# A change to a kernel

A Trainium2 kernel in raw Bass. Each change is traced through the code before it is run; then its result is given, and at the end why.

## The inputs

The reference program's inputs, by name, type and shape:

~~~text
x: float32 [6250, 256]
src: int32 [100000]
dst: int32 [100000]
edge_weight1: float32 [100000, 1]
L0_gnn_mW1: float32 [513, 256]
L0_gnn_mb1: float32 [256]
L0_gnn_ln_g: float32 [256]
L0_gnn_ln_b: float32 [256]
L0_gnn_mW2: float32 [256, 256]
L0_gnn_mb2: float32 [256]
L0_gnn_uW1: float32 [512, 256]
L0_gnn_ub1: float32 [256]
L0_gnn_uW2: float32 [256, 256]
L0_gnn_ub2: float32 [256]
L0_ffn_router_w: float32 [8, 256]
L0_ffn_w1: float32 [8, 256, 256]
L0_ffn_b1: float32 [8, 256]
L0_ffn_w2: float32 [8, 256, 256]
L0_ffn_b2: float32 [8, 256]
~~~

## The kernel

This version passes the check below. Parts that the changes do not touch are left out, as marked.

~~~python
from contextlib import ExitStack
import numpy as np
import concourse.bass as bass
from concourse import mybir
from concourse.alu_op_type import AluOpType as ALU
f32, bf16, i32 = mybir.dt.float32, mybir.dt.bfloat16, mybir.dt.int32
i16 = mybir.dt.int16
ACT = mybir.ActivationFunctionType
AX = mybir.AxisListType
P = 128
N, D, E, X = 6250, 256, 100000, 8
KC = D // P
NB = 125
BK = N // NB
EC = E // NB
CQ = 4
CF = 2 * CQ
GC = 50
NG = EC // GC
SB = 10
NS = GC // SB
# ... lines 22 to 26 left out
G = ((E + NG * BK * (CQ - 1)) // CQ + BK * (CT - 1)) // CT
PAIRS = -(-G // 2)
TB = 4
TAILS = -(-PAIRS // TB)
TR = 2 * TB
TP = TAILS
# ... lines 33 to 52 left out
NP2 = BK // 2
K2 = 2
XT = 2 * -(-(K2 * N + X * (P - 1)) // (2 * P))
XW = D + 1
XD = 8
assert XT + 16 <= P
class Step:
    def __init__(self, it, unroll, c):
        self.it, self.unroll, self.c = it, unroll, c
    def __sub__(self, lag):
        return Step(self.it, self.unroll, self.c - lag)
    def __add__(self, lead):
        return Step(self.it, self.unroll, self.c + lead)
    def of(self, scale=1, add=0):
        const = scale * self.c + add
        return const if isinstance(self.it, int) else self.it * (scale * self.unroll) + const
    def per(self, d, scale=1, add=0):
        const = scale * (self.c // d) + add
        return const if isinstance(self.it, int) else self.it * (scale * self.unroll // d) + const
    def mod(self, k):
        return self.c % k
    def within(self, n):
        return not isinstance(self.it, int) or 0 <= self.c < n
def pipeline(eng, n, depth, unroll, step, enter=None, peel=1):
    first = max(peel, -(-depth // unroll))
    last = (n - 1) // unroll
    assert last > first
    for b in range(first):
        if enter:
            enter(b)
        for c in range(unroll):
            step(Step(0, unroll, b * unroll + c))
    with eng.Fori(0, last - first) as it:
        if enter:
            enter(it + first)
        for c in range(unroll):
            step(Step(it, unroll, first * unroll + c))
    for m in range(last * unroll, n + depth):
        if enter and m % unroll == 0:
            enter(m // unroll)
        step(Step(0, unroll, m))
def wait(eng, sem, value):
    if isinstance(value, int) and value <= 0:
        return
    eng.wait_ge(sem, value)
# ... lines 98 to 101 left out
def gnn_moe_kernel(nc, x, src, dst, edge_w, mW1, mb1, ln_g, ln_b, mW2, mb2, uW1, ub1, uW2, ub2,
                   router_w, w1, b1, w2, b2, out):
    ctx = ExitStack()
    with ctx:
        def sb(name, shape, dt=f32):
            return ctx.enter_context(nc.sbuf_tensor(name, shape, dt))
        def sem(name):
            return ctx.enter_context(nc.semaphore(name))
        ctx.enter_context(nc.allow_non_contiguous_dma(reason="small vectors laid along partitions"))
# ... lines 111 to 117 stand in the diff
        srcd = nc.dram_tensor("tile_sources", (1, G * P), bf16).ap()
        wtd = nc.dram_tensor("tile_weights", (3, G * P), bf16).ap()
        tabd = nc.dram_tensor("tile_blocks", (2, P, TABP), i32).ap()
        ablk = sb("ablk", [P, BK, 3, D], bf16)
        agg = sb("agg", [P, BK, D])
        rec = sb("rec", [P, G, 2])
# ... lines 124 to 128 left out
        ident = sb("ident", [P, P])
# ... lines 130 to 134 left out
        ps = ctx.enter_context(nc.psum_tensor("ps", [P, 8, 512], f32))
# ... lines 136 to 144 left out
        e = slice(0, NB)
# ... lines 146 to 155 left out
        nch, lc, before, delta, step_of, lcp, fresh = [chunks() for _ in range(7)]
# ... lines 157 to 171 left out
        onesh = cut(P // 2, dt=bf16)
# ... lines 173 to 183 left out
        W1ab = cut(KC * 2 * D, "p (k n) -> p k n", k=KC)
        mb1b = cut(D)
        atmp = mb1b
        lng = cut(KC)
        lnb = cut(KC)
        late = at[0]
        w1c = cut(D)
        wcp = cut(3 * D // 2, "p (k n) -> p k n", dt=bf16, k=3)
        uout = work[:, late:late + KC * 2 * NB].rearrange("p (k u n) -> p k u n", k=KC, u=2)
        mbp = cut(D // 2, dt=bf16)
        uW1h = cut(KC * D, "p (k n) -> p k n", k=KC)
# ... lines 195 to 208 left out
        prods = prod.rearrange("p r c b -> p (r c b)")
# ... lines 210 to 252 left out
        sorted_ps = sem("columns_sorted")
        staged = sem("chunks_staged")
# ... lines 255 to 262 left out
        cols_tr = sem("columns_turned")
        rel_copied = sem("rel_copied")
# ... lines 265 to 276 left out
        hn_tr = sem("hn_tr")
        hnT_ready = sem("hnT_ready")
        ab_ready = sem("ab_ready")
        b_copied = sem("ab_copied")
        c2_ready = sem("second_part")
        c3_ready = sem("third_part")
        a_taken = sem("a_taken")
        b_stored = sem("b_stored")
# ... lines 285 to 292 stand in the diff
                sp.dma_start(srci[e], src.rearrange("(p c) -> p c", p=NB)).then_inc(src_in, 16)
                sp.dma_start(dsti[e], dst.rearrange("(p c) -> p c", p=NB)).then_inc(edges_in, 16)
                sp.dma_start(dwt[e], edge_w.rearrange("(p c) o -> p (c o)", p=NB)).then_inc(edges_in, 16)
                sp.wait_ge(zeros_set, 1)
                zeros = rec[0:TP, :, :].rearrange("p g f -> p (g f)")[:, 0:CT * CF * TR // 2]
                for k in range(2):
                    for p in TPARTS:
                        sp.dma_start(recd[k * (CH // 2):(k + 1) * (CH // 2), :].rearrange("(t r) f -> t (r f)", t=TP)[p],
                                     zeros[p]).then_inc(zeros_out, 16)
                xv = x.rearrange("(t p) f -> p t f", p=NB)
                for t in range(0, BK, 10):
                    for p in PARTS:
                        sp.dma_start(agg[p, t:t + 10, :], xv[p, t:t + 10, :]).then_inc(x_in, 16)
                for h in range(2):
                    sp.dma_start(W1ab[:, :, h * D:(h + 1) * D],
# ... lines 308 to 314 left out
                sp.dma_start(uW1h, uW1[0:D, :].rearrange("(k p) n -> p k n", p=P)).then_inc(u_in, 16)
# ... lines 316 to 320 left out
                sp.dma_start(ablk[NB:P, :, :, :].rearrange("p b k n -> p b (k n)"), row).then_inc(wcol_in, 16)
                sp.wait_ge(blk_ready, 2)
                sp.dma_start(tabd.rearrange("h p k -> p h k"), tblki).then_inc(blk_out, 16)
                def stores(t):
                    sp.wait_ge(b_copied, 2 * (t + 1))
                    for p in PARTS:
                        sp.dma_start(dstd[t * NB + p.start:t * NB + p.stop, :], agg[p, t, :]).then_inc(b_stored, 16)
# ... lines 328 to 340 stand in the diff
                sp.wait_ge(pads_set, 2)
                tabline = tabd.rearrange("h p k -> h (p k)")
                sp.dma_start(tabrow[:, PADT:PADT + P * TABP], tabline[0:1]).then_inc(blk_in, 16)
                sp.dma_start(tabdve[:, PADD:PADD + P * TABP], tabline[1:2]).then_inc(blk_in, 16)
                for k in range(4):
                    sp.wait_ge(rows_ready, k + 1)
# ... lines 347 to 354 stand in the diff
            @block.gpsimd
            def _(pool):
                nc.gpsimd.memset(rec[:, :, :], 0.0).then_inc(zeros_set, 1)
                nc.gpsimd.iota(iota_f[:, :], pattern=[[1, P]], base=0, channel_multiplier=0,
                               allow_small_or_imprecise_dtypes=True).then_inc(consts, 1)
                nc.gpsimd.memset(onesf, 1.0).then_inc(consts, 1)
                nc.gpsimd.memset(ident[:, :], 0.0).then_inc(consts, 1)
                nc.gpsimd.memset(onesh, 1.0).then_inc(consts, 1)
# ... lines 363 to 365 left out
                nc.gpsimd.iota(pidn[:, :], pattern=[[1, 1]], base=0, channel_multiplier=1,
                               allow_small_or_imprecise_dtypes=True).then_inc(consts, 1)
                nc.gpsimd.iota(gidx, pattern=[[1, TABP]], base=0, channel_multiplier=TABP,
                               allow_small_or_imprecise_dtypes=True).then_inc(consts, 1)
                nc.gpsimd.iota(jj, pattern=[[0, NG], [P, KQ]], base=0, channel_multiplier=1,
                               allow_small_or_imprecise_dtypes=True).then_inc(consts, 1)
                nc.gpsimd.iota(spare, pattern=[[SPARE, NG]], base=CH, channel_multiplier=0,
                               allow_small_or_imprecise_dtypes=True).then_inc(consts, 1)
                pool.wait_ge(consts, 11)
                nc.gpsimd.affine_select(out=ident[:, :], in_=ident[:, :], compare_op=ALU.not_equal, fill=1.0,
                                        base=0, pattern=[[-1, P]], channel_multiplier=1).then_inc(consts, 1)
                nc.gpsimd.affine_select(out=tri, in_=onesf, compare_op=ALU.is_gt, fill=0.0,
                                        base=0, pattern=[[1, P]], channel_multiplier=-1).then_inc(consts, 1)
# ... lines 379 to 385 left out
                o, h = slice(0, 1), slice(0, 65)
                after(nc.gpsimd.tensor_copy(wcp[o, 0], w1c[o]))
                after(nc.gpsimd.tensor_tensor(w1c[o], w1c[o], wcp[o, 0], ALU.subtract))
                after(nc.gpsimd.tensor_copy(wcp[o, 1], w1c[o]))
                after(nc.gpsimd.tensor_tensor(w1c[o], w1c[o], wcp[o, 1], ALU.subtract))
                nc.gpsimd.tensor_copy(wcp[o, 2], w1c[o]).then_inc(wcol_ready, 1)
                after(nc.gpsimd.memset(mbp[h], 0.0))
                for k in range(3):
                    row = slice(32 * k, 32 * k + 1)
                    after(nc.gpsimd.tensor_copy(part[h], mb1b[h]))
                    nc.gpsimd.tensor_copy(mbp[row], part[row]).then_inc(bias_ready, 1)
                    pool.wait_ge(bias_ready, k + 1)
                    if k < 2:
                        after(nc.gpsimd.tensor_tensor(mb1b[h], mb1b[h], part[h], ALU.subtract))
                pool.wait_ge(home_ready, 1)
                pool.wait_ge(zeros_out, 64)
                for g in range(NG):
# ... lines 403 to 408 stand in the diff
                for i in range(RG):
                    pool.wait_ge(scat[i], 16 * KQ * (NG // RG))
                for p in TPARTS:
                    nc.gpsimd.dma_start(recl[p], recd[0:CH, :].rearrange("(t r) f -> t (r f)", t=TP)[p]).then_inc(recl_in, 16)
# ... lines 413 to 416 left out
            def _(dve):
# ... lines 418 to 432 left out
                link(v.tensor_scalar(blkf[e], blkf[e], RND, None, ALU.subtract))
                dve.wait_ge(consts, 14)
                for g in range(NG - 1):
                    block_one_hots(g)
                dve.wait_ge(zeros_out, 64)
                block_one_hots(NG - 1)
# ... lines 439 to 466 left out
                v.tensor_tensor(tt[64:65], lc[64:65, :, 0:BK], step_of[64:65, :, 0:BK], ALU.subtract).then_inc(lc_ready, 1)
# ... lines 468 to 499 left out
                def positions(g):
                    dve.wait_ge(rank_ps, g + 1)
                    for s in range(NS + 1):
                        if s < NS:
# ... lines 504 to 506 left out
                        if s > 0:
                            dve.wait_ge(rank_taken, g * NS + s)
                            link(v.tensor_reduce(out=pos[e, (s - 1) * SB:s * SB], in_=prod[e, (s - 1) % 2], axis=AX.X, op=ALU.add))
# ... lines 510 to 517 left out
                def operands(g, s):
                    m = g * NS + s
                    r = m % RI
                    wait(dve, sorted_ps, m - RI + 1)
                    wait(dve, lov_ready, m - 1)
                    wait(dve, w_ready, m - 1)
                    cols = slice(s * SB, (s + 1) * SB)
# ... lines 525 to 530 left out
                    v.tensor_tensor(lov[e, r, :, 0, :], lo1[e, m % 2],
                                    val[e, g * GC + s * SB:g * GC + (s + 1) * SB, 0:1].to_broadcast([NB, SB, LO]),
                                    ALU.mult).then_inc(lov_ready, 1)
# ... lines 534 to 540 stand in the diff
                def node_parts(m):
                    if m % 2 == 1 and m >= 3:
                        second((m - 3) // 2)
                    if m % 2 == 0 and m >= 4:
                        third((m - 4) // 2)
# ... lines 546 to 556 left out
                for g in range(NG):
                    for s in range(NS - 2):
                        operands(g, s)
                        node_parts(g * NS + s)
                    if g + 1 < NG:
                        positions(g + 1)
                    operands(g, NS - 2)
                    node_parts(g * NS + NS - 2)
                    if g + 1 < NG:
                        split_a()
                    operands(g, NS - 1)
                    node_parts(g * NS + NS - 1)
                    if g + 1 < NG:
                        dve.wait_ge(lov_ready, (g + 1) * NS)
                        split_b()
                for t in range(BK - LATE - 1, BK - 5):
                    third(t - 1)
                    second(t)
# ... lines 575 to 578 left out
                    v.tensor_scalar(lnbb[:, k], onesf, lnb[:, k:k + 1], None, ALU.mult).then_inc(w2g_ready, 1)
                dve.wait_ge(w2m_ready, 1)
                for k in range(KC):
# ... lines 582 to 591 stand in the diff
                link(v.tensor_scalar(relt.bitcast(i32), packi, 13, None, ALU.arith_shift_right))
                link(v.tensor_scalar(packi, packi, (1 << 13) - 1, None, ALU.bitwise_and))
                link(v.tensor_copy(dstt, packi))
# ... lines 595 to 599 left out
                link(v.tensor_tensor(wres, pairs[:, :, 1], rowf[:, 1], ALU.subtract))
                link(v.tensor_copy(rowf[:, 2], wres))
                dve.sem_inc(rows_ready, 1)
                link(v.tensor_tensor(wres, wres, rowf[:, 2], ALU.subtract))
                v.tensor_copy(rowf[:, 3], wres).then_inc(rows_ready, 1)
                dve.wait_ge(cols_tr, 2)
# ... lines 606 to 611 stand in the diff
                    act.wait_ge(tt_ps, NG // 2 * (h + 1))
                    nc.scalar.activation(tt[0:NC, NG // 2 * h:NG // 2 * (h + 1), :],
                                         ps[0:NC, 6 + h, 0:NG // 2 * BK].rearrange("p (g b) -> p g b", b=BK),
                                         ACT.Copy).then_inc(tt_ready, 1)
                def mean(t):
                    nc.scalar.activation(ps[e, 7, 0:D], agg[e, t, :], ACT.Copy, scale=-1.0 / D,
                                         accum_out=negm[e, t:t + 1]).then_inc(stat_mean, 1)
                def spread(t):
                    act.wait_ge(stat_mean, t + 1)
                    wait(act, stat_sq, t)
                    nc.scalar.activation(ps[e, 7, D:2 * D], agg[e, t, :], ACT.Square, bias=negm[e, t:t + 1],
                                         accum_out=sqs[e, t:t + 1]).then_inc(stat_sq, 1)
                def normal(t):
                    nc.scalar.activation(agg[e, t, :], agg[e, t, :], ACT.Identity, bias=sqs[e, t:t + 1],
# ... lines 626 to 643 stand in the diff
                def weights(m):
                    wait(act, sorted_ps, m - RI + 1)
                    act.wait_ge(lo_ready, m + 1)
                    for c in range(SB):
                        last = nc.scalar.activation(lov[e, m % RI, c, 1, :], lo1[e, m % 2, c, :], ACT.Copy,
# ... lines 649 to 664 left out
                normal(0)
                weights(0)
                for m in range(NG * NS):
                    if m + 1 < NG * NS:
                        weights(m + 1)
                    if m % NS == NS - 1:
                        g = m // NS
                        act.wait_ge(sorted_ps, m + 1)
                        wait(act, scat[g % RG], 16 * KQ * (g // RG))
                        nc.scalar.activation(stage[:, g % RG, :].rearrange("p (n f) -> p f n", f=2),
                                             ps[:, 5, 0:2 * LO].rearrange("p (f n) -> p f n", f=2), ACT.Copy).then_inc(staged, 1)
                    t = m // 2
                    if m % 2 == 0:
                        turned(t)
                        if t > 0:
                            second(t - 1)
                    else:
# ... lines 682 to 699 stand in the diff
                def position_sums(g):
                    wait(pe, rank_taken, g * NS)
                    for s in range(NS):
                        for j in range(s * NS, s * NS + NS):
                            t_.matmul(ps[:, s, (j - s * NS) * CB * BK:(j + 1 - s * NS) * CB * BK],
                                      ahead[0:65, j:j + 1].to_broadcast([65, P]),
                                      tt[0:65, g, :].unsqueeze(1).to_broadcast([65, CB, BK]), start=(j == s * NS), stop=False)
                    for s in range(NS):
                        cols = ps[:, s, 0:SB * BK].rearrange("p (c r b) -> p c r b", r=CB, b=BK)
                        t_.matmul(cols[:, :, 1, :], onesh[e, :],
                                  one_hot(g)[e, s * SB:(s + 1) * SB, :].rearrange("p (c r) b -> p c r b", r=CB)[:, :, 0, :],
                                  start=False, stop=False)
                    for s in range(NS):
                        last = t_.matmul(ps[:, s, 0:SB * BK], trib[e, :],
# ... lines 714 to 717 left out
                for g in range(NG):
                    pe.wait_ge(oh_ready, g + 1)
                    h, at_g = g // (NG // 2), g % (NG // 2) * BK
                    for c in range(GC):
                        w = NC - 1 - c // CB
                        last = t_.matmul(ps[0:NC, 6 + h, at_g:at_g + BK], pick[e, w:w + NC], one_hot(g)[e, c, :],
                                         start=(c == 0), stop=(c == GC - 1))
                    last.then_inc(tt_ps, 1)
                for h in range(2):
                    pe.wait_ge(tt_ready, h + 1)
                    t_.matmul(ps[:, h, 0:NG // 2 * BK], onesh[0:NC, :],
                              tt[0:NC, NG // 2 * h:NG // 2 * (h + 1), :].rearrange("p g b -> p (g b)"),
# ... lines 730 to 752 stand in the diff
                pe.wait_ge(u_in, 16)
                pe.wait_ge(w_in, 16 * 8)
                pe.wait_ge(bias_ready, 3)
                for g in range(NG):
                    if g + 1 < NG:
                        position_sums(g + 1)
                    wait(pe, staged, g)
                    for s in range(NS):
                        m = g * NS + s
# ... lines 762 to 764 left out
                        for c in range(SB):
                            last = t_.matmul(ps[:, 5, 0:2 * LO], hi1[e, r, c, :],
                                             lov[e, r, c].rearrange("p f n -> p (f n)"),
                                             start=(s + c == 0), stop=(s * SB + c == GC - 1))
                        last.then_inc(sorted_ps, 1)
                        if m % 2 == 0:
# ... lines 771 to 778 stand in the diff
                    nc.tensor.matmul(ps[:, 0, 0:D], onesf, W2g[:, k], start=(k == 0), stop=(k == KC - 1))
                for k in range(KC):
# ... lines 781 to 788 stand in the diff
                    for k in range(TR):
# ... lines 790 to 795 stand in the diff
        NB8 = 4
        NEWTON = 3
# ... lines 798 to 800 left out
        sa = cut(RS * 2 * D, "p (r u n) -> p r u n", r=RS, u=2)
# ... lines 802 to 813 left out
        def messages():
            n_pairs, n_tails = PAIRS, TAILS
            own = []
            def sem(name):
                own.append(nc.alloc_semaphore(name=name))
                return own[-1]
# ... lines 820 to 834 left out
            with nc.Block() as block:
# ... lines 836 to 845 left out
                def _(pool):
                    def gather(m):
# ... lines 848 to 851 left out
                        for u in range(2):
                            c = (r * 2 + u)
                            pool.indirect_dma_start(bg[:, r, u, :], None, dstd,
                                                    bass.IndirectOffsetOnAxis(ap=stage_i[:, c:c + 1], axis=0)).then_inc(gath[r], 16)
# ... lines 856 to 860 left out
                def _(dve):
                    v = nc.vector
                    def stage_idx(m, pairs):
                        c = 2 * m.mod(RB)
                        n = min(2 * pairs, 2 * (n_pairs - m.c)) if isinstance(m.it, int) else 2 * pairs
                        v.tensor_copy(stage_i[:, c:c + n], rec[:, bass.ds(m.of(2), n), 1].bitcast(i32)).then_inc(idx_st, 1)
# ... lines 867 to 918 left out
                    def step(m):
# ... lines 920 to 924 left out
                        if isinstance(m.it, int) and m.c < AC:
                            v.memset(agg[:, m.c * (BK // AC):(m.c + 1) * (BK // AC), :], 0.0).then_inc(agg_clear, 1)
# ... lines 927 to 963 left out
                def _(act):
                    def step(m):
                        wait(act, pe_steps, m.of(1, 0))
                        a = m - LC
                        if a.within(n_pairs):
                            nc.scalar.activation(sT[:, a.mod(RT)].rearrange("p u k n -> p (u k n)"), ps[:, 3 + a.mod(2), :],
                                                 ACT.Copy).then_inc(sT_ready, 1)
# ... lines 971 to 992 left out
                def _(pe):
                    t_ = nc.tensor
# ... lines 995 to 1122 left out
        n_ = slice(0, NB)
        UA, U1, U2, UT, UL = 1, 2, 4, 5, 6
        def update(eng, step):
            pipeline(eng, NP2, UL, RH, step, peel=2)
        with nc.Block() as block:
            @block.sync
            def _(sp):
                sp.dma_start(uW1s, uW1[D:2 * D, :].rearrange("(k p) n -> p k n", p=P)).then_inc(uw_in, 16)
                sp.dma_start(uW2s, uW2.rearrange("(k p) n -> p k n", p=P)).then_inc(uw_in, 16)
# ... lines 1132 to 1138 stand in the diff
                def step(m):
                    a = m - UA
                    if a.within(NP2):
                        wait(sp, y1b_ready, a.of(1, -1))
                        sp.dma_start(un[a.mod(2)], ud[bass.ds(a.of(), 1)].rearrange("t p k u n -> (t p) k (u n)")).then_inc(un_in[a.mod(2)], 16)
                    s = m.mod(RP)
                    if m.within(NP2):
                        wait(sp, xh_ready, m.of(1, 1 - RP))
                        rows = x[bass.ds(m.of(2 * NB), 2 * NB), :].rearrange("(u p) f -> p u f", p=NB)
# ... lines 1148 to 1150 left out
                pipeline(sp, NP2, UA, RP, step, peel=2)
                for g in range(NP2 * XD // 2, XT, XD // 2):
                    d, o = min(XD // 2, XT - g), g % XD
                    sp.dma_start(xsv[:, g:g + d, :], padrow[:, o:o + d]).then_inc(xpads_out, 16)
# ... lines 1155 to 1160 left out
                sp.wait_ge(xpads_out, 16 * -(-XT // (XD // 2)))
            @block.gpsimd
            def _(pool):
                nc.gpsimd.memset(padrow, 0.0).then_inc(padrow_set, 1)
                pool.wait_ge(padrow_set, 1)
                nc.gpsimd.iota(padrow[:, :, D].bitcast(i32), pattern=[[P, XD]], base=K2 * N,
                               channel_multiplier=1).then_inc(padrow_set, 1)
                nc.gpsimd.memset(half3, -0.5).then_inc(half3_ready, 1)
                pool.wait_ge(half3_ready, 1)
                def step(m):
                    a = m - U2
                    if a.within(NP2):
                        pool.wait_ge(var3_ready, a.of(1, 1))
                        nc.gpsimd.tensor_tensor(mv3[n_, bass.ds(a.of(2), 2), 1], var3[a.mod(2)][n_], half3[n_], ALU.pow).then_inc(rstd3_ready, 1)
                update(pool, step)
            @block.vector
            def _(dve):
# ... lines 1178 to 1182 left out
                def step(m):
# ... lines 1184 to 1191 left out
                    if a.within(NP2):
# ... lines 1193 to 1202 left out
                        for u in range(2):
                            t = bass.ds(a.of(2, u), 1)
                            v.bn_stats(raw3[n_, u], agg[n_, t, :].rearrange("p t f -> p (t f)")).then_inc(raw3_ready, 1)
# ... lines 1206 to 1228 left out
            def _(act):
                act.wait_ge(uw_in, 64)
                act.wait_ge(rw_tr, 1)
                nc.scalar.activation(rws, ps[:, 7, 0:KC * X].rearrange("p (k e) -> p k e", k=KC), ACT.Copy).then_inc(rwT_ready, 1)
                def step(m):
                    if m.within(NP2):
                        wait_apart(act, agg_tr, m.of(1, -1), passed_act)
                        nc.scalar.activation(aggcp[m.mod(2)][n_], agg[n_, bass.ds(m.of(2), 2), :], ACT.Copy).then_inc(aggcp_ready, 1)
                    a = m - UA
                    if a.within(NP2):
                        act.wait_ge(agg_tr, a.of(1, 1))
                        wait(act, y1_ps, a.of(1, -1))
                        nc.scalar.activation(aggT[a.mod(2)], ps[:, a.mod(2), 0:4 * NB].rearrange("p (k n) -> p k n", k=KC),
                                             ACT.Copy).then_inc(aggT_ready, 1)
# ... lines 1243 to 1259 left out
                    if a.within(NP2):
                        wait_apart(act, lg_ps, a.of(1, 1), passed_act)
                        nc.scalar.activation(lg[n_, bass.ds(a.of(2), 2), :],
                                             ps[n_, 5, 0:2 * X].rearrange("p (u e) -> p u e", u=2), ACT.Copy).then_inc(lg_ready, 1)
                    a = m - UT
                    if a.within(NP2):
                        act.wait_ge(tb_tr, a.of(1, 1))
                        wait(act, lg_ps, a.of(1, -1))
                        nc.scalar.activation(tT[a.mod(2)], ps[:, 3, 0:4 * NB].rearrange("p (k n) -> p k n", k=KC),
                                             ACT.Copy).then_inc(tT_ready, 1)
                update(act, step)
            @block.tensor
            def _(pe):
                t_ = nc.tensor
# ... lines 1274 to 1350 left out
        with nc.Block() as block:
            @block.gpsimd
            def _(pool):
# ... lines 1354 to 1357 left out
                nc.gpsimd.iota(home, pattern=[[K2 * NB, BK], [1, K2]], base=0, channel_multiplier=K2).then_inc(iox_ready, 1)
# ... lines 1359 to 1361 left out
                nc.gpsimd.affine_select(out=tri2, in_=ones2, compare_op=ALU.is_gt, fill=0.0,
                                        base=0, pattern=[[1, P]], channel_multiplier=-1).then_inc(iox_ready, 1)
# ... lines 1364 to 1372 left out
            def _(dve):
# ... lines 1374 to 1384 left out
                v.tensor_tensor(lg[n_], lg[n_], wide(m1), ALU.subtract).then_inc(sh_ready, 1)
# ... lines 1386 to 1423 left out
                link(v.tensor_tensor(slot[n_].rearrange("p e k t -> p e (k t)"), slot[n_].rearrange("p e k t -> p e (k t)"),
                                     xbase[n_].unsqueeze(2).to_broadcast([NB, X, K2 * BK]), ALU.add))
                link(v.tensor_tensor(slotf, slotf, takf, ALU.mult))
                link(v.tensor_reduce(out=xposf[n_].rearrange("p k t -> p (k t)"),
                                     in_=slot[n_].rearrange("p e k t -> p (k t) e"), axis=AX.X, op=ALU.add))
# ... lines 1429 to 1434 left out
            def _(pe):
                t_ = nc.tensor
                pe.wait_ge(xcnt_ready, 1)
                t_.matmul(ps[:, 4, 0:X], tri2[n_, :], xcnt[n_], start=True, stop=True).then_inc(xpre_ready, 1)
                t_.matmul(ps[:, 5, 0:X], ones2[n_], xcnt[n_], start=True, stop=True).then_inc(xpre_ready, 1)
        XP = XT // 2
        RX, RY, RS = 8, 4, 4
        L1, L2H, L2 = 1, 2, 3
        cut(0, restart=True)
        ts = cut(RS * K2 * XW, "p (r k w) -> p r k w", r=RS, k=K2)
        tslot = cut(RS * K2, "p (r k) -> p r k", dt=i32, r=RS)
        xs = cut(RX * 2 * XW, "p (r u w) -> p r u w", r=RX, u=2)
# ... lines 1447 to 1450 left out
        hT = cut(2 * 2 * D, "p (r n) -> p r n", r=2)
        tsr = ts.bitcast(i32)
        xsr = xs.bitcast(i32)
        w1f = w1s.rearrange("p k e n -> p k (e n)")
# ... lines 1455 to 1460 stand in the diff
        xs_tr = sem("xs_tr")
        xsT_ready = sem("xsT_ready")
# ... lines 1463 to 1470 left out
        with nc.Block() as block:
            @block.sync
            def _(sp):
                for r in range(RS):
                    sp.wait_ge(ts_out[r], 16 * K2 * len(range(r, BK, RS)))
                def step(m):
                    r = m.mod(RX)
                    wait(sp, y_out[m.mod(RY)], m.per(RY, 32, -32))
                    sp.dma_start(xs[:, r], xsd[bass.ds(m.of(2 * P), 2 * P), :].rearrange("(u p) w -> p u w", p=P)).then_inc(xs_in[r], 16)
# ... lines 1480 to 1491 stand in the diff
                    if y.within(XP):
                        r = y.mod(RY)
                        wait_apart(pool, yb_ready, y.of(1, 1), passed_pool)
                        for u in range(2):
                            pool.indirect_dma_start(yd, bass.IndirectOffsetOnAxis(ap=xsr[:, y.mod(RX), u, D:XW], axis=0),
                                                    yb[:, r, u], None).then_inc(y_out[r], 16)
                pipeline(pool, XP, L2, RX, step)
# ... lines 1499 to 1501 left out
            def _(dve):
                v = nc.vector
                def route(m):
                    r = m.mod(RS)
                    wait(dve, ts_out[r], m.per(RS, 16 * K2, 0))
                    wait(dve, xt_added, m.of(1, 1 - RS))
                    t = bass.ds(m.of(), 1)
                    v.tensor_scalar(ts[n_, r, :, 0:D], agg[n_, t, :].to_broadcast([NB, K2, D]),
                                    mv3[n_, t, 1], mv3[n_, t, 0], ALU.mult, ALU.add).then_inc(ts_parts, 1)
                    v.tensor_copy(tsr[n_, r, :, D], home[n_, t, :].rearrange("p t k -> p (t k)"))
                    v.tensor_copy(tslot[n_, r], xposi[n_, t, :].rearrange("p t k -> p (t k)")).then_inc(ts_ready, 1)
# ... lines 1513 to 1519 stand in the diff
                    for j in range(2 * L2):
                        v.reg_mov(regs[j], 0 if isinstance(it, int) and it == 0 else regs[2 * RX + j])
                    v.load(regs[2 * L2:], tabrow[0:1, bass.ds(it * (2 * RX) + PADT, 2 * RX)])
                    offs[:] = [v.snap(r, min_val=0, max_val=(X - 1) * D) for r in regs]
                def step(m):
                    b = m.c % RX if isinstance(m.it, int) else m.c - RX
                    a = m - L1
                    if a.within(XP):
                        dve.wait_ge(h_ps, a.of(1, 1))
                        wait(dve, hg_ready, a.of(1, 0))
                        for u in range(2):
                            o = offs[2 * (b + L2 - L1) + u]
                            last = v.tensor_tensor(hb[:, u], ps[:, 1, u * D:(u + 1) * D], b1b[:, bass.ds(o, D)], ALU.add)
                        last.then_inc(hb_ready, 1)
                    a = m - L2
                    if a.within(XP):
# ... lines 1536 to 1538 left out
                        for u in range(2):
                            o = offs[2 * b + u]
                            last = v.tensor_tensor(yb[:, r, u], ps[:, 3, u * D:(u + 1) * D], b2b[:, bass.ds(o, D)], ALU.add)
                        last.then_inc(yb_ready, 1)
                pipeline(dve, XP, L2, RX, step, enter)
            @block.scalar
            def _(act):
                def step(m):
                    if m.within(XP):
                        act.wait_ge(xs_tr, m.of(1, 1))
                        wait(act, h_ps, m.of(1, -1))
                        nc.scalar.activation(xsT[:, m.mod(2)], ps[:, 0, :], ACT.Copy).then_inc(xsT_ready, 1)
# ... lines 1551 to 1556 left out
                    if a.within(XP):
                        act.wait_ge(h_tr, a.of(1, 1))
                        wait(act, y_ps, a.of(1, -1))
                        nc.scalar.activation(hT[:, a.mod(2)], ps[:, 2, :], ACT.Copy).then_inc(hT_ready, 1)
                pipeline(act, XP, L2, RX, step)
            @block.tensor
            def _(pe):
                t_ = nc.tensor
# ... lines 1565 to 1621 left out
        with nc.Block() as block:
# ... lines 1623 to 1633 left out
            def _(act):
# ... lines 1635 to 1641 left out
                for r in range(RF):
                    act.wait_ge(o_out[r], 32 * len(range(r, NP2, RF)))
# ... lines 1644 to 1675 left out
~~~

## The check

Each version is built for the chip and then run in the instruction-level simulator with its race detector on. The run must end, and the outputs must be finite and agree with the reference within bounds. A version can fail by a data race, a semaphore race, a deadlock, NaN or inf, wrong values, a read of memory that it has not written, or a refusal by the build. The simulator fills memory that was never written with NaN and refuses most reads of bytes that still belong to an earlier tile.

## Change 1, to the kernel above

~~~diff
--- before.py
+++ after.py
@@ -111,7 +111,7 @@
         recd = nc.dram_tensor("edge_records", (CH + NG * SPARE, CF), f32).ap()
         dstd = nc.dram_tensor("dst_half", (N, D), f32).ap()
         wcd = nc.dram_tensor("edge_weight_column", (3, D), bf16).ap()
-        xsd = nc.dram_tensor("routed_tokens", (XT * P, XW), f32).ap()
+        xsd = nc.dram_tensor("routed_tokens", (XT * P + 8 * (P - NB), XW), f32).ap()
         yd = nc.dram_tensor("expert_rows", (K2 * N + XD * P, D), f32).ap()
         xtabd = nc.dram_tensor("tile_experts", (P, 1), i32).ap()
         ud = nc.dram_tensor("update_node_half", (NP2, P, KC, 2, NB), f32).ap()
@@ -285,8 +285,22 @@
         u_in = sem("u_in")
         u_ps = sem("u_ps")
         u_copied = sem("u_copied")
-        u_stored = sem("u_stored")
+        u_stored = [sem("u_stored0"), sem("u_stored1")]
         LATE = BK - NG * NS // 2
+        MID = BK - 2
+        uouts = [uout, prods[:, 0:KC * 2 * NB].rearrange("p (k u n) -> p k u n", k=KC, u=2)]
+        def late(t):
+            return t >= BK - LATE
+        def ab_bank(t):
+            return 4 if late(t) and t % 2 else 6
+        def u_bank(t):
+            return 5 if late(t) and t % 2 else 7
+        def u_half(t):
+            return t // 2 % 2 if late(t) else 0
+        def u_before(t):
+            return sum(u_half(2 * p) == u_half(t - t // BK) for p in range(t // 2))
+        def u_buffer(t):
+            return uouts[u_half(t)]
         with nc.Block() as block:
             @block.sync
             def _(sp):
@@ -328,13 +342,13 @@
                     if t % 2:
                         sp.wait_ge(u_copied, t + 1)
                         sp.dma_start(ud[t // 2].rearrange("p k u n -> p (k u n)"),
-                                     uout.rearrange("p k u n -> p (k u n)")).then_inc(u_stored, 16)
+                                     u_buffer(t).rearrange("p k u n -> p (k u n)")).then_inc(u_stored[u_half(t)], 16)
                 for t in range(BK - LATE):
                     stores(t)
                 sp.wait_ge(sorted_ps, EC // SB)
                 sp.dma_start(W2raw.rearrange("p (k n) -> p k n", k=KC),
                              mW2.rearrange("(k p) n -> p k n", p=P)).then_inc(w2_in, 16)
-                for t in range(BK - LATE, BK):
+                for t in range(BK - LATE, MID):
                     stores(t)
                 sp.wait_ge(scat_done, 1)
                 sp.wait_ge(blk_out, 16)
@@ -347,8 +361,11 @@
                     line = srcd if k == 0 else wtd[k - 1:k, :]
                     for p in TPARTS:
                         sp.dma_start(line.rearrange("a (t n) -> (a t) n", t=TP)[p], rowf[p, k]).then_inc(rows_out, 16)
+                for t in range(MID, BK):
+                    stores(t)
                 sp.wait_ge(b_stored, 32 * BK)
-                sp.wait_ge(u_stored, 16 * NP2)
+                sp.wait_ge(u_stored[0], 16 * u_before(BK))
+                sp.wait_ge(u_stored[1], 16 * (NP2 - u_before(BK)))
                 sp.wait_ge(wcol_in, 16)
                 sp.wait_ge(blk_in, 32)
                 sp.wait_ge(rows_out, 128)
@@ -403,6 +420,11 @@
                     i = g % RG
                     pool.wait_ge(staged, g + 1)
                     for k in range(KQ):
+                        m = (g + 1) * NS + k // 3
+                        if m < NG * NS and k % 3 == 0:
+                            pool.wait_ge(sorted_ps, m + 1)
+                        elif m < NG * NS and k % 3 == 1:
+                            pool.wait_ge(ab_ready if m % 2 else hn_tr, m // 2 + 1)
                         nc.gpsimd.indirect_dma_start(
                             recd, bass.IndirectOffsetOnAxis(ap=home[:, g, k:k + 1], axis=0),
                             stage[:, i, k * CF:(k + 1) * CF], None).then_inc(scat[i], 16)
@@ -534,7 +556,7 @@
                 def second(t):
                     dve.wait_ge(b_copied, 2 * (t + 1))
                     wait(dve, c3_ready, t)
-                    v.tensor_tensor(atmp[e], ps[e, 6, 0:D], ablk[e, t, 0], ALU.subtract).then_inc(a_taken, 1)
+                    v.tensor_tensor(atmp[e], ps[e, ab_bank(t), 0:D], ablk[e, t, 0], ALU.subtract).then_inc(a_taken, 1)
                 def third(t):
                     dve.wait_ge(c2_ready, t + 1)
                     v.tensor_tensor(ablk[e, t, 2], atmp[e], ablk[e, t, 1], ALU.subtract).then_inc(c3_ready, 1)
@@ -582,10 +604,9 @@
                     v.scalar_tensor_tensor(out=W2c[:, k], in0=ps[:, 0, 0:D], scalar=-1.0 / D, in1=W2g[:, k],
                                            op0=ALU.mult, op1=ALU.add)
                 link(v.tensor_tensor(b2c[:, :], b2c[:, :], ps[:, 1, 0:D], ALU.add))
-                for t in range(BK - 5, BK):
+                for t in range(BK - 5, MID):
                     third(t - 1)
                     second(t)
-                third(BK - 1)
                 dve.wait_ge(recl_in, 32)
                 pairs = recl.rearrange("p (n f) -> p n f", f=2)
                 link(v.tensor_copy(packi, pairs[:, :, 0]))
@@ -606,6 +627,10 @@
                 for h in range(2):
                     v.tensor_copy(rec[:, :, 1].bitcast(i32).rearrange("p (t k) -> p k t", k=TR)[:, 4 * h:4 * h + 4, :],
                                   ps[:, 2 + h, 0:4 * TP].rearrange("p (k t) -> p k t", k=4)).then_inc(dst_copied, 1)
+                for t in range(MID, BK):
+                    third(t - 1)
+                    second(t)
+                third(BK - 1)
             @block.scalar
             def _(act):
                 for h in range(2):
@@ -626,18 +651,18 @@
                                          scale=mv1[e, t, 1:2]).then_inc(hn_ready, 1)
                 def turned(t):
                     act.wait_ge(hn_tr, t + 1)
-                    nc.scalar.activation(agg[:, t, 0:KC * NB], ps[:, 7, 0:KC * NB], ACT.Copy).then_inc(hnT_ready, 1)
+                    nc.scalar.activation(agg[:, t, 0:KC * NB], ps[:, u_bank(t), 0:KC * NB], ACT.Copy).then_inc(hnT_ready, 1)
                 def update_half(t):
                     act.wait_ge(u_ps, t + 1)
                     if t % 2 == 0:
-                        wait(act, u_stored, 16 * (t // 2))
-                    nc.scalar.activation(uout[:, :, t % 2, :], ps[:, 7, D:D + KC * NB].rearrange("p (f n) -> p f n", f=KC),
+                        wait(act, u_stored[u_half(t)], 16 * u_before(t))
+                    nc.scalar.activation(u_buffer(t)[:, :, t % 2, :], ps[:, u_bank(t), D:D + KC * NB].rearrange("p (f n) -> p f n", f=KC),
                                          ACT.Copy).then_inc(u_copied, 1)
                 def halves(t):
                     act.wait_ge(ab_ready, t + 1)
                     act.wait_ge(rank_taken, NS * (min((3 * D * (t + 1) - 1) // (GC * BK), NG - 2) + 1))
-                    nc.scalar.activation(ablk[e, t, 0], ps[e, 6, 0:D], ACT.Copy).then_inc(b_copied, 1)
-                    nc.scalar.activation(agg[e, t, :], ps[e, 6, D:2 * D], ACT.Copy).then_inc(b_copied, 1)
+                    nc.scalar.activation(ablk[e, t, 0], ps[e, ab_bank(t), 0:D], ACT.Copy).then_inc(b_copied, 1)
+                    nc.scalar.activation(agg[e, t, :], ps[e, ab_bank(t), D:2 * D], ACT.Copy).then_inc(b_copied, 1)
                 def second(t):
                     act.wait_ge(a_taken, t + 1)
                     nc.scalar.activation(ablk[e, t, 1], atmp[e], ACT.Copy).then_inc(c2_ready, 1)
@@ -682,18 +707,23 @@
                         normal(t + 1)
                         update_half(t)
                         halves(t)
+                normal(BK - LATE + 1)
+                turned(BK - LATE)
                 for t in range(BK - LATE, BK):
-                    turned(t)
+                    if t == MID:
+                        act.wait_ge(cols_tr, 1)
+                        for h in range(2):
+                            nc.scalar.activation(rec[:, :, 0].rearrange("p (t k) -> p k t", k=TR)[:, 4 * h:4 * h + 4, :],
+                                                 ps[:, h, 0:4 * TP].rearrange("p (k t) -> p k t", k=4),
+                                                 ACT.Copy).then_inc(rel_copied, 1)
+                    if t + 1 < BK:
+                        turned(t + 1)
                     second(t - 1)
-                    if t + 1 < BK:
-                        normal(t + 1)
+                    if t + 2 < BK:
+                        normal(t + 2)
                     update_half(t)
                     halves(t)
                 second(BK - 1)
-                act.wait_ge(cols_tr, 1)
-                for h in range(2):
-                    nc.scalar.activation(rec[:, :, 0].rearrange("p (t k) -> p k t", k=TR)[:, 4 * h:4 * h + 4, :],
-                                         ps[:, h, 0:4 * TP].rearrange("p (k t) -> p k t", k=4), ACT.Copy).then_inc(rel_copied, 1)
             @block.tensor
             def _(pe):
                 t_ = nc.tensor
@@ -730,23 +760,29 @@
                               start=True, stop=True).then_inc(cnt_ps, 1)
                 def turn(t):
                     pe.wait_ge(hn_ready, t + 1)
-                    wait(pe, u_copied, t)
+                    if not late(t - 1):
+                        wait(pe, u_copied, t)
+                    elif late(t - 2):
+                        pe.wait_ge(u_copied, t - 1)
+                    else:
+                        pe.wait_ge(staged, NG)
                     for k in range(KC):
-                        last = t_.transpose(ps[:, 7, k * NB:(k + 1) * NB], agg[e, t, k * P:(k + 1) * P], ident[e, e])
+                        last = t_.transpose(ps[:, u_bank(t), k * NB:(k + 1) * NB], agg[e, t, k * P:(k + 1) * P], ident[e, e])
                     last.then_inc(hn_tr, 1)
                 def products(t):
                     hT = agg[:, t, 0:KC * NB].rearrange("p (k n) -> p k n", k=KC)
                     pe.wait_ge(hnT_ready, t + 1)
                     for f in range(KC):
                         for k in range(KC):
-                            last = t_.matmul(ps[:, 7, D + f * NB:D + (f + 1) * NB], uW1h[:, k, f * P:(f + 1) * P], hT[:, k, :],
+                            last = t_.matmul(ps[:, u_bank(t), D + f * NB:D + (f + 1) * NB], uW1h[:, k, f * P:(f + 1) * P], hT[:, k, :],
                                              start=(k == 0), stop=(k == KC - 1))
                     last.then_inc(u_ps, 1)
-                    wait(pe, a_taken, t)
-                    wait(pe, b_copied, 2 * t)
+                    last = t - late(t - 1)
+                    wait(pe, a_taken, last)
+                    wait(pe, b_copied, 2 * last)
                     for k in range(KC):
-                        t_.matmul(ps[e, 6, :], hT[:, k, :], W1ab[:, k, :], start=(k == 0), stop=False)
-                    t_.matmul(ps[e, 6, 0:D], onesh[0:65, e], mbp[0:65], start=False, stop=True).then_inc(ab_ready, 1)
+                        t_.matmul(ps[e, ab_bank(t), :], hT[:, k, :], W1ab[:, k, :], start=(k == 0), stop=False)
+                    t_.matmul(ps[e, ab_bank(t), 0:D], onesh[0:65, e], mbp[0:65], start=False, stop=True).then_inc(ab_ready, 1)
                 pe.wait_ge(tri_ready, 4)
                 pe.wait_ge(lc_ready, 2)
                 position_sums(0)
@@ -771,8 +807,9 @@
                             turn(m // 2)
                         else:
                             products(m // 2)
+                turn(BK - LATE)
                 for t in range(BK - LATE, BK - 5):
-                    turn(t)
+                    turn(t + 1)
                     products(t)
                 pe.wait_ge(w2g_ready, 2 * KC)
                 for k in range(KC):
@@ -781,8 +818,8 @@
                     last = nc.tensor.matmul(ps[:, 1, 0:D], lnbb[:, k], W2raw[:, k * D:(k + 1) * D],
                                             start=(k == 0), stop=(k == KC - 1))
                 last.then_inc(w2m_ready, 1)
-                for t in range(BK - 5, BK):
-                    turn(t)
+                for t in range(BK - 5, MID):
+                    turn(t + 1)
                     products(t)
                 pe.wait_ge(cols_ready, 1)
                 for q, cols in enumerate((relt, dstt)):
@@ -790,6 +827,10 @@
                         last = t_.transpose(ps[:, 2 * q + k // 4, k % 4 * TP:(k % 4 + 1) * TP], cols[:, k * P:(k + 1) * P],
                                             ident[0:TP, 0:TP])
                     last.then_inc(cols_tr, 1)
+                for t in range(MID, BK):
+                    if t + 1 < BK:
+                        turn(t + 1)
+                    products(t)
                 pe.wait_ge(dst_copied, 2)
         RE, RB, RS, RT, RO, RQ = 4, 8, 8, 4, 2, 8
         LP, LS, LX, LC, LM, LZ, LG = 1, 2, 4, 5, 8, 9, 10
@@ -1132,7 +1173,7 @@
                 sp.dma_start(ub1T, ub1.rearrange("(k p) -> p k", p=P)).then_inc(uw_in, 16)
                 sp.dma_start(rwr[0:X], router_w).then_inc(uw_in, 16)
                 sp.wait_ge(padrow_set, 2)
-                xsv = xsd.rearrange("(g p) f -> p g f", p=P)
+                xsv = xsd[0:XT * P, :].rearrange("(g p) f -> p g f", p=P)
                 def empty_slots(m):
                     half = padrow[:, XD // 2 * m.mod(2):XD // 2 * (m.mod(2) + 1)]
                     sp.dma_start(xsv[:, bass.ds(m.of(XD // 2), XD // 2), :], half).then_inc(xpads_out, 16)
@@ -1455,6 +1496,7 @@
         w2f = w2s.rearrange("p k e n -> p k (e n)")
         ts_parts = sem("ts_parts")
         ts_ready = sem("ts_ready")
+        ts_spare = sem("ts_spare")
         xt_added = sem("xt_added")
         ts_out = [sem(f"ts_out{r}") for r in range(RS)]
         xs_in = [sem(f"xs_in{r}") for r in range(RX)]
@@ -1480,12 +1522,16 @@
                 pipeline(sp, XP, 0, RX, step)
             @block.gpsimd
             def _(pool):
+                tail = slice(P // 4 * 3, P)
+                nc.gpsimd.memset(ts[tail], 0.0).then_inc(ts_spare, 1)
+                nc.gpsimd.iota(tslot[tail].rearrange("p r k -> p (r k)"), pattern=[[P - NB, RS * K2]],
+                               base=XT * P + tail.start - NB, channel_multiplier=1).then_inc(ts_spare, 1)
                 def route(m):
                     r = m.mod(RS)
                     wait_apart(pool, ts_ready, m.of(1, 1), passed_pool)
                     for k in range(K2):
-                        pool.indirect_dma_start(xsd, bass.IndirectOffsetOnAxis(ap=tslot[n_, r, k:k + 1], axis=0),
-                                                ts[n_, r, k], None).then_inc(ts_out[r], 16)
+                        pool.indirect_dma_start(xsd, bass.IndirectOffsetOnAxis(ap=tslot[:, r, k:k + 1], axis=0),
+                                                ts[:, r, k], None).then_inc(ts_out[r], 16)
                 pipeline(pool, BK, 0, RS, route)
                 def step(m):
                     y = m - L2
@@ -1513,7 +1559,9 @@
                     dve.wait_ge(ts_parts, m.of(1, 1))
                     v.tensor_tensor(agg[n_, t, :].rearrange("p t f -> p (t f)"), agg[n_, t, :].rearrange("p t f -> p (t f)"),
                                     ts[n_, r, 0, 0:D], ALU.add).then_inc(xt_added, 1)
-                pipeline(dve, BK, 0, RS, route)
+                dve.wait_ge(ts_spare, 2)
+                for t in range(BK):
+                    route(Step(0, RS, t))
                 regs = [v.alloc_register(f"expert_of_tile{j}") for j in range(2 * (RX + L2))]
                 offs = [None] * (2 * (RX + L2))
                 def enter(it):
~~~

### Trace

1. The diff in order:
- `xsd` gains `8 * (P - NB)` = 24 rows.
- `u_stored` becomes two semaphores. `MID`, `uouts`, `late`, `ab_bank`, `u_bank`, `u_half`, `u_before` and `u_buffer` are new, so late nodes alternate PSUM banks 6/4 and 7/5.
- SP: `stores` use the new buffers, t = 48, 49 move to the end, and the final waits are split.
- Pool: waits on `sorted_ps`, `ab_ready` and `hn_tr` pace the scatters.
- DVE: `second` reads `ab_bank(t)`, and t = 48, 49 come after the record decode.
- ACT: `turned`, `update_half` and `halves` use the new banks, the tail is skewed by one, and the `rel_copied` copies move to t = 48.
- PE: `turn` and `products` get new banks and waits, `turn(t + 1)` precedes `products(t)`, and the last two follow `cols_tr`.
- `xsv` is sliced. The routing scatter uses 128 partitions with a Pool memset and iota under `ts_spare`, and the DVE route is unrolled.

2. Constants: BK = 50, NG = 16, NS = 5, so LATE = 10, late nodes are 40..49 and MID = 48. The earlier integer `late = at[0]` is used to cut `uout` before `def late(t)` rebinds the name, so `uout` is unaffected. Any later integer use would lie in left-out lines.

3. Can bank 5 be overwritten while it still holds sorted columns? `turn(41)` has `late(40)` true and `late(39)` false, so it takes `pe.wait_ge(staged, NG)`. The last `staged` copy has read bank 5 by then. `turn(42)` returns to bank 7 and waits `u_copied` 41, which covers `update_half(40)`, the last reader of that bank. `turn(40)` waits `u_copied` 40, covering node 39. `turn(49)` waits 48, covering node 47 in bank 5. No gap.

4. Bank 4 held rank sums. `products(41)` has `last` = 40 and waits `a_taken` 40 and `b_copied` 80. The 40th `a_taken` comes from `second(39)`, which DVE issues after its main loop. `positions(15)` lies earlier on DVE and waits `rank_taken` up to 80 before its last reduce, so the reads of bank 4 precede it. `products(42)` waits 41 and 82, which covers both readers of bank 6 for node 40. `products(49)` waits 48 and 96, covering node 47 in bank 4. Each bank starts with `start=True` at k = 0 over all 512 columns, so the later bias matmul adds to fresh sums.

5. Within bank 7 or 5, does PE write while ACT reads? `products(t)` waits `hnT_ready` t+1, so the turned copy is finished. The early `turn(t+1)` is in the other bank. The Trainium skill makes two engines in one bank and quadrant an error; here the parity keeps them apart.

6. Store counts: `u_half` is 0 for pairs 0..20, 22 and 24, and 1 for 21 and 23. `update_half(40)` waits 16*20 and `update_half(42)` waits nothing. `update_half(44)` waits 16*21, `update_half(46)` waits 16 on the second semaphore, and `update_half(48)` waits 16*22. At each of these exactly that many DMAs on that semaphore have been issued, so later completions cannot fill the count. `u_before(50)` tests `u_half(49)` = 0 and gives 23, and the other final wait is 2*16. The sum is 25 = NP2.

7. The second buffer is `prods[:, 0:500]`. Is `prod` still being read when ACT writes it at t = 42? ACT has just run `second(41)`, which waited `a_taken` 42, after all `positions`. The reads through `prod` are over. The dtype and any later alias such as `W2raw`, `W2g` or `lnbb` stand in left-out lines; this stays an unproved spot. The size from `prod[e, s % 2]` with SB = 10 and BK = 50 is 1000 elements, enough for 500.

8. Tail progress, first trips: ACT issues `normal(41)` and `turned(40)`, and PE `turn(40)` needs `hn_ready` 41, given by the loop's `normal(40)`. PE at t = 40 does `turn(41)`, which needs `hn_ready` 42 and `staged` 16, both produced before ACT blocks at `turned(41)`. Middle, t = 46: `turn(47)` needs `normal(47)` from iteration 45 and `u_copied` 46 from `update_half(45)`. No cycle.

9. Around MID: PE ends `products(47)` and waits `cols_ready`. DVE needs `second(47)`, thus `b_copied` 96 from ACT iteration 47, which needs no `cols_tr`. DVE then decodes. PE raises `cols_tr`, ACT copies banks 0 and 1, and DVE copies banks 2 and 3. ACT `turned(49)` needs PE `turn(49)`, with `normal(49)` from iteration 47 and `u_copied` 48. DVE `third(47)` needs ACT `second(47)`, issued after `turned(49)`. SP has stored pair 22 at t = 45, so `update_half(48)` is not held by its moved stores. This ends in progress too.

10. Of the decode buffers, `packi`, `relt` and `dstt` are now written before `products(48)`; nothing orders `rowf` against it. If they overlaid `W1ab`, `uW1h` or `atmp`, that would be a race or wrong values. Their cuts are left out, so the printed lines neither show nor exclude it. `recl` was already filled without waiting for the products, which is safe as before.

11. Pool pacing: a group has at most (6250 + 150)/4 = 1600 slots, thus 13 chunks of 128 if `KQ` is sized that way, and k//3 reaches 4. For g = 0 the waits are on m = 5..9, for g = 14 on m = 75..79, and for g = 15 none. ACT's `staged` for group g needs scatters of g - RG, whose waits reach at most the last m of group g - RG + 1. Those PE matmuls, turns and products depend on ACT steps issued before that staging copy. The k = 12 wait needs only `sorted_ps`, which ACT awaits itself. No deadlock even at RG = 1.

12. Routing: XT = 106, so XT*P = 13568. The iota gives partition 125 + c the value 13568 + 3j + c, with j = 0..7 and c = 0..2, at most 13591, and the tensor has 13592 rows. Partitions 96..124 get throwaway values that DVE overwrites after `dve.wait_ge(ts_spare, 2)`. The memset zeroes `ts` partitions 96..127 in all four slots, so rows 125..127 are written before any read. Start 96 with 32 partitions is an aligned quadrant. Pool's scatter waits `ts_ready`, which follows both fills through DVE.

13. Do repeated scatters to spare rows race? Slot r, k owns three rows of its own. The next use of the slot comes after DVE waited `ts_out[r]` for 32*(c//4) and raised `ts_ready`. Indices inside one DMA are unique, as the Trainium skill's DMA page requires. Reads of `xsd` cover XP*256 = 13568 rows, so the spare rows are never loaded. `xsv` is sliced to the same length.

14. The unrolled DVE route uses `Step(0, RS, t)`: `of` gives t and `per` gives 32*(t//4), the same counts as Pool's loop. t = 49 waits `ts_out[1]` 384, the 12 earlier uses of slot 1.

15. No printed access fails. The riskiest printed one is `turn(41)` into bank 5, closed by `pe.wait_ge(staged, NG)`. What remains is overlay of `prods` or the decode buffers in left-out cuts, which would appear as a race or as wrong values. The forecast is a pass.

Verdict before the run: it passes the check (chance of passing: 70 in 100).

### Result

The version passed the check. It also gave the right result on a Trainium2 chip.

## Why change 1 passed

A near version failed with a semaphore race:

~~~text
SemaphoreRace: SP (I-262) increments semaphore 166:u_stored from 336 to 352 and is not ordered after Activation (I-4548)'s wait for it >= 336, which can be met by SP (I-254) (incremented it to 336) and also by this update: on hardware the wait may pass after either.
~~~

From that version to this one:

~~~diff
--- before.py
+++ after.py
@@ -286,5 +286,5 @@
         u_ps = sem("u_ps")
         u_copied = sem("u_copied")
-        u_stored = sem("u_stored")
+        u_stored = [sem("u_stored0"), sem("u_stored1")]
         LATE = BK - NG * NS // 2
         MID = BK - 2
@@ -296,6 +296,10 @@
         def u_bank(t):
             return 5 if late(t) and t % 2 else 7
+        def u_half(t):
+            return t // 2 % 2 if late(t) else 0
+        def u_before(t):
+            return sum(u_half(2 * p) == u_half(t - t // BK) for p in range(t // 2))
         def u_buffer(t):
-            return uouts[t // 2 % 2 if late(t) else 0]
+            return uouts[u_half(t)]
         with nc.Block() as block:
             @block.sync
@@ -339,5 +343,5 @@
                         sp.wait_ge(u_copied, t + 1)
                         sp.dma_start(ud[t // 2].rearrange("p k u n -> p (k u n)"),
-                                     u_buffer(t).rearrange("p k u n -> p (k u n)")).then_inc(u_stored, 16)
+                                     u_buffer(t).rearrange("p k u n -> p (k u n)")).then_inc(u_stored[u_half(t)], 16)
                 for t in range(BK - LATE):
                     stores(t)
@@ -361,5 +365,6 @@
                     stores(t)
                 sp.wait_ge(b_stored, 32 * BK)
-                sp.wait_ge(u_stored, 16 * NP2)
+                sp.wait_ge(u_stored[0], 16 * u_before(BK))
+                sp.wait_ge(u_stored[1], 16 * (NP2 - u_before(BK)))
                 sp.wait_ge(wcol_in, 16)
                 sp.wait_ge(blk_in, 32)
@@ -651,5 +656,5 @@
                     act.wait_ge(u_ps, t + 1)
                     if t % 2 == 0:
-                        wait(act, u_stored, 16 * (t // 2 - (t // 2 > (BK - LATE) // 2)))
+                        wait(act, u_stored[u_half(t)], 16 * u_before(t))
                     nc.scalar.activation(u_buffer(t)[:, :, t % 2, :], ps[:, u_bank(t), D:D + KC * NB].rearrange("p (f n) -> p f n", f=KC),
                                          ACT.Copy).then_inc(u_copied, 1)
~~~

The easiest place to break is reuse of `uout` by `update_half(44)`. By then SP may have both pair 20's store (buffer 0) and pair 21's store (buffer 1) in flight.

The near version counted both on one `u_stored`. Its wait `16 * (t // 2 - (t // 2 > (BK - LATE) // 2))` gives 16 * 21 = 336 at t = 44. Pair 20 takes the semaphore to 336 and pair 21 takes it from 336 to 352, the two SP increments and the Activation wait value in the message. The message names instructions, not t; the match to pairs 20 and 21 follows from those values.

The deciding rule is in the message and in the Trainium skill's DMA page: DMAs in flight on one semaphore can fill each other's count, so the page advises one semaphore per in-flight slot. Otherwise ACT could overwrite `uout` while pair 20's store still reads it. On a chip the near version was not run.

Here `.then_inc(u_stored[u_half(t)], 16)` puts pair 21 on the second semaphore. `wait(act, u_stored[u_half(t)], 16 * u_before(t))` asks 336 of the first, where exactly pairs 0..20 have been issued. Pairs 22, 23 and 24 wait 336, 16 and 352 on their own semaphores, again every store issued there so far.

The trace in hindsight. The forecast was right. Step 6 decided it: it recounted `u_before` at t = 40 to 48 and noted that each wait equals all stores issued on that semaphore, "so later completions cannot fill the count". That is the near version's fault, stated before the message was seen. Steps 7 and 10 left the overlay of `prods` and of the decode buffers to left-out cuts; the pass found no such race in the simulator, and the chip's right result agrees. Step 11 rested on a guessed `KQ` of 13 and an unseen `RG`. Step 15 named `turn(41)` as the riskiest access, while the store count was the place the near version broke.

To carry over. When a single buffer with a DMA store becomes two alternating ones and the wait is loosened to leave the newest store in flight, check whether that newer store increments the same semaphore. If it does, its completions can meet the wait meant for the older store.
